# Top-64 threshold in the second attention layer: pivot margin and the per-head exact fallback

A Trainium2 kernel in raw Bass, reviewed for correctness before it was run.

## The reference

~~~python
import numpy as np
import jax
import jax.numpy as jnp
def _softmax(x, axis=-1):
    return jax.nn.softmax(x, axis=axis)
def _gelu(x):
    return jax.nn.gelu(x, approximate=True)
def _silu(x):
    return jax.nn.silu(x)
def _sigmoid(x):
    return jax.nn.sigmoid(x)
def _layernorm(x, axis=-1, eps=1e-05):
    m = jnp.mean(x, axis=axis, keepdims=True)
    v = jnp.var(x, axis=axis, keepdims=True)
    return (x - m) / jnp.sqrt(v + eps)
def _scatter_add(tgt, idx, src, axis=0):
    return tgt.at[idx].add(src)
def _segment_sum(src, seg, n):
    return jax.ops.segment_sum(src, seg, n)
kernel_name = 'mk_sandwich_d2_jaxref_r8_ad9cd8'
def setup_inputs(seed: int=0):
    np.random.seed(seed)
    _w = jnp.asarray
    def _L0_attn_setup():
        import jax, jax.numpy as jnp
        import numpy as np
        B, S, E, H = (4, 512, 128, 16)
        D = E // H
        def _phi(x):
            return jax.nn.elu(x) + 1.0
        key = jax.random.key(seed)
        k1, k2, k3 = jax.random.split(key, 3)
        x = jax.random.normal(k1, (B, S, E), dtype=jnp.float32)
        W_qkv = jax.random.normal(k2, (E, 3 * E), dtype=jnp.float32) * E ** (-0.5)
        b_qkv = jnp.zeros((3 * E,), dtype=jnp.float32)
        W_proj = jax.random.normal(k3, (E, E), dtype=jnp.float32) * E ** (-0.5)
        b_proj = jnp.zeros((E,), dtype=jnp.float32)
        return {'x': x, 'W_qkv': W_qkv, 'b_qkv': b_qkv, 'W_proj': W_proj, 'b_proj': b_proj}
    _L0_attn_in = _L0_attn_setup()
    def _L0_ffn_setup():
        import jax, jax.numpy as jnp
        import numpy as np
        B, S, D_MODEL, D_FF, E, R, TOP_K = (4, 256, 128, 512, 8, 16, 2)
        key = jax.random.key(seed)
        ks = jax.random.split(key, 9)
        sd = 1.0 / np.sqrt(D_MODEL)
        return {'hidden_states': jax.random.normal(ks[0], (B, S, D_MODEL), jnp.float32), 'wi': jax.random.normal(ks[1], (D_FF, D_MODEL), jnp.float32) * sd, 'bi': jax.random.normal(ks[2], (D_FF,), jnp.float32) * 0.01, 'wo': jax.random.normal(ks[3], (D_MODEL, D_FF), jnp.float32) * (1.0 / np.sqrt(D_FF)), 'bo': jax.random.normal(ks[4], (D_MODEL,), jnp.float32) * 0.01, 'lora_A': jax.random.normal(ks[5], (E, R, D_MODEL), jnp.float32) * sd, 'lora_B': jax.random.normal(ks[6], (E, D_FF, R), jnp.float32) * 0.02, 'gate_w': jax.random.normal(ks[7], (E, D_MODEL), jnp.float32) * sd, 'gate_b': jax.random.normal(ks[8], (E,), jnp.float32) * 0.01}
    _L0_ffn_in = _L0_ffn_setup()
    def _L1_attn_setup():
        import jax, jax.numpy as jnp
        import numpy as np
        B, N, DIM = (2, 256, 128)
        H, DH = (16, 64)
        M = 16
        K = 64
        SCALE = DH ** (-0.5)
        NEG_INF = -jnp.inf
        key = jax.random.key(seed)
        ks = jax.random.split(key, 9)
        s = 0.02
        return {'x': jax.random.normal(ks[0], (B, N, DIM), jnp.float32), 'Wq': jax.random.normal(ks[1], (DIM, H * DH), jnp.float32) * s, 'Wkv': jax.random.normal(ks[2], (DIM, 2 * H * DH), jnp.float32) * s, 'Wo': jax.random.normal(ks[3], (H * DH, DIM), jnp.float32) * s, 'bo': jnp.zeros((DIM,), jnp.float32), 'pre_proj': jax.random.normal(ks[4], (H, H), jnp.float32), 'post_proj': jax.random.normal(ks[5], (H, H), jnp.float32), 'mem_k': jax.random.normal(ks[6], (H, M, DH), jnp.float32), 'mem_v': jax.random.normal(ks[7], (H, M, DH), jnp.float32)}
    _L1_attn_in = _L1_attn_setup()
    def _L1_ffn_setup():
        import jax, jax.numpy as jnp
        import numpy as np
        H = 128
        I = 256
        E = 8
        B, S = (2, 512)
        EPS = 1e-05
        INIT = 0.02
        def _layernorm(x, w, b):
            mu = jnp.mean(x, axis=-1, keepdims=True)
            var = jnp.mean(jnp.square(x - mu), axis=-1, keepdims=True)
            return (x - mu) * jax.lax.rsqrt(var + EPS) * w + b
        key = jax.random.key(seed)
        ks = jax.random.split(key, 9)
        return {'hidden_states': jax.random.normal(ks[0], (B, S, H), jnp.float32), 'ln_w': jnp.ones((H,), jnp.float32), 'ln_b': jnp.zeros((H,), jnp.float32), 'router_w': jax.random.normal(ks[1], (H, E), jnp.float32) * INIT, 'gate_w': jax.random.normal(ks[2], (E, H, I), jnp.float32) * INIT, 'up_w': jax.random.normal(ks[3], (E, H, I), jnp.float32) * INIT, 'down_w': jax.random.normal(ks[4], (E, I, H), jnp.float32) * INIT, 'sh_gate': jax.random.normal(ks[5], (H, I), jnp.float32) * INIT, 'sh_up': jax.random.normal(ks[6], (H, I), jnp.float32) * INIT, 'sh_down': jax.random.normal(ks[7], (I, H), jnp.float32) * INIT}
    _L1_ffn_in = _L1_ffn_setup()
    _d = {'L0_attn_x': _L0_attn_in['x'], 'L0_attn_W_qkv': _L0_attn_in['W_qkv'], 'L0_attn_b_qkv': _L0_attn_in['b_qkv'], 'L0_attn_W_proj': _L0_attn_in['W_proj'], 'L0_attn_b_proj': _L0_attn_in['b_proj'], 'L0_ffn_wi': _L0_ffn_in['wi'], 'L0_ffn_bi': _L0_ffn_in['bi'], 'L0_ffn_wo': _L0_ffn_in['wo'], 'L0_ffn_bo': _L0_ffn_in['bo'], 'L0_ffn_lora_A': _L0_ffn_in['lora_A'], 'L0_ffn_lora_B': _L0_ffn_in['lora_B'], 'L0_ffn_gate_w': _L0_ffn_in['gate_w'], 'L0_ffn_gate_b': _L0_ffn_in['gate_b'], 'L1_attn_Wq': _L1_attn_in['Wq'], 'L1_attn_Wkv': _L1_attn_in['Wkv'], 'L1_attn_Wo': _L1_attn_in['Wo'], 'L1_attn_bo': _L1_attn_in['bo'], 'L1_attn_pre_proj': _L1_attn_in['pre_proj'], 'L1_attn_post_proj': _L1_attn_in['post_proj'], 'L1_attn_mem_k': _L1_attn_in['mem_k'], 'L1_attn_mem_v': _L1_attn_in['mem_v'], 'L1_ffn_ln_w': _L1_ffn_in['ln_w'], 'L1_ffn_ln_b': _L1_ffn_in['ln_b'], 'L1_ffn_router_w': _L1_ffn_in['router_w'], 'L1_ffn_gate_w': _L1_ffn_in['gate_w'], 'L1_ffn_up_w': _L1_ffn_in['up_w'], 'L1_ffn_down_w': _L1_ffn_in['down_w'], 'L1_ffn_sh_gate': _L1_ffn_in['sh_gate'], 'L1_ffn_sh_up': _L1_ffn_in['sh_up'], 'L1_ffn_sh_down': _L1_ffn_in['sh_down']}
    _x0 = _d['L0_attn_x']
    _d['L0_attn_x'] = jax.random.normal(jax.random.fold_in(jax.random.key(seed), 1), (1, 2048, 128), dtype=_x0.dtype)
    del _x0
    return _d
def reference(L0_attn_x, L0_attn_W_qkv, L0_attn_b_qkv, L0_attn_W_proj, L0_attn_b_proj, L0_ffn_wi, L0_ffn_bi, L0_ffn_wo, L0_ffn_bo, L0_ffn_lora_A, L0_ffn_lora_B, L0_ffn_gate_w, L0_ffn_gate_b, L1_attn_Wq, L1_attn_Wkv, L1_attn_Wo, L1_attn_bo, L1_attn_pre_proj, L1_attn_post_proj, L1_attn_mem_k, L1_attn_mem_v, L1_ffn_ln_w, L1_ffn_ln_b, L1_ffn_router_w, L1_ffn_gate_w, L1_ffn_up_w, L1_ffn_down_w, L1_ffn_sh_gate, L1_ffn_sh_up, L1_ffn_sh_down):
    def _L0_attn_ref(x, W_qkv, b_qkv, W_proj, b_proj):
        import jax, jax.numpy as jnp
        import numpy as np
        B, S, E, H = (4, 512, 128, 16)
        D = E // H
        def _phi(x):
            return jax.nn.elu(x) + 1.0
        b, s, _ = x.shape
        qkv = (x @ W_qkv + b_qkv).reshape(b, s, 3, H, D)
        q, k, v = (qkv[:, :, 0], qkv[:, :, 1], qkv[:, :, 2])
        pq, pk = (_phi(q), _phi(k))
        kv = jnp.einsum('bshd,bshm->bhmd', pk, v)
        z = 1.0 / (jnp.einsum('bshd,bhd->bsh', pq, pk.sum(axis=1)) + 1e-06)
        attn = jnp.einsum('bshd,bhmd,bsh->bshm', pq, kv, z)
        attn = attn.reshape(b, s, H * D)
        _proj = attn @ W_proj + b_proj
        return attn
    def _L0_ffn_ref(hidden_states, wi, bi, wo, bo, lora_A, lora_B, gate_w, gate_b):
        import jax, jax.numpy as jnp
        import numpy as np
        B, S, D_MODEL, D_FF, E, R, TOP_K = (4, 256, 128, 512, 8, 16, 2)
        logits = jnp.einsum('bsd,ed->bse', hidden_states, gate_w) + gate_b
        scores = jax.nn.softmax(logits, axis=-1)
        top_v, top_i = jax.lax.top_k(scores, TOP_K)
        val_sum = top_v.sum(axis=-1)
        out = jnp.zeros_like(hidden_states)
        for e in range(E):
            count = (top_i == e).sum(axis=-1).astype(hidden_states.dtype)
            gate = count * val_sum
            inter = jnp.einsum('bsd,fd->bsf', hidden_states, wi) + bi + jnp.einsum('bsr,fr->bsf', jnp.einsum('bsd,rd->bsr', hidden_states, lora_A[e]), lora_B[e])
            h = jax.nn.relu(inter)
            expert_out = jnp.einsum('bsf,df->bsd', h, wo) + bo
            out = out + gate[..., None] * expert_out
        return out
    def _L1_attn_ref(x, Wq, Wkv, Wo, bo, pre_proj, post_proj, mem_k, mem_v):
        import jax, jax.numpy as jnp
        import numpy as np
        B, N, DIM = (2, 256, 128)
        H, DH = (16, 64)
        M = 16
        K = 64
        SCALE = DH ** (-0.5)
        NEG_INF = -jnp.inf
        b, n, _ = x.shape
        q = (x @ Wq).reshape(b, n, H, DH).transpose(0, 2, 1, 3)
        kv = x @ Wkv
        k, v = jnp.split(kv, 2, axis=-1)
        k = k.reshape(b, n, H, DH).transpose(0, 2, 1, 3)
        v = v.reshape(b, n, H, DH).transpose(0, 2, 1, 3)
        k = jnp.concatenate([jnp.broadcast_to(mem_k, (b, H, M, DH)), k], axis=2)
        v = jnp.concatenate([jnp.broadcast_to(mem_v, (b, H, M, DH)), v], axis=2)
        j = n + M
        dots = jnp.einsum('bhid,bhjd->bhij', q, k) * SCALE
        dots = jnp.einsum('bhij,hk->bkij', dots, pre_proj)
        causal = jnp.triu(jnp.ones((n, j), bool), j - n + 1)
        dots = jnp.where(causal, NEG_INF, dots)
        topk_vals = jax.lax.top_k(dots, K)[0]
        thresh = topk_vals[..., -1:]
        dots = jnp.where(dots < thresh, NEG_INF, dots)
        attn = jax.nn.softmax(dots, axis=-1)
        out = jnp.einsum('bhij,bhjd->bhid', attn, v)
        out = out.transpose(0, 2, 1, 3).reshape(b, n, H * DH)
        return out @ Wo + bo
    def _L1_ffn_ref(hidden_states, ln_w, ln_b, router_w, gate_w, up_w, down_w, sh_gate, sh_up, sh_down):
        import jax, jax.numpy as jnp
        import numpy as np
        H = 128
        I = 256
        E = 8
        B, S = (2, 512)
        EPS = 1e-05
        INIT = 0.02
        def _layernorm(x, w, b):
            mu = jnp.mean(x, axis=-1, keepdims=True)
            var = jnp.mean(jnp.square(x - mu), axis=-1, keepdims=True)
            return (x - mu) * jax.lax.rsqrt(var + EPS) * w + b
        b, s, h = hidden_states.shape
        normed = _layernorm(hidden_states, ln_w, ln_b)
        xf = normed.reshape(-1, h)
        logits = xf @ router_w
        top_idx = jnp.argmax(logits, axis=-1)
        top_score = jax.nn.sigmoid(jnp.max(logits, axis=-1))
        def body(acc, ew):
            g, u, d, e = ew
            w = jnp.where(top_idx == e, top_score, 0.0)[:, None]
            xe = xf * w
            hmid = jax.nn.silu(xe @ g) * (xe @ u)
            return (acc + hmid @ d, None)
        routed, _ = jax.lax.scan(body, jnp.zeros_like(xf), (gate_w, up_w, down_w, jnp.arange(E)))
        shared = jax.nn.silu(xf @ sh_gate) * (xf @ sh_up) @ sh_down
        moe_out = (routed + shared).reshape(b, s, h)
        return hidden_states + moe_out
    x = L0_attn_x
    x = x + _layernorm(_L0_attn_ref(_layernorm(x, axis=-1), L0_attn_W_qkv, L0_attn_b_qkv, L0_attn_W_proj, L0_attn_b_proj), axis=-1)
    x = x + _layernorm(_L0_ffn_ref(_layernorm(x, axis=-1), L0_ffn_wi, L0_ffn_bi, L0_ffn_wo, L0_ffn_bo, L0_ffn_lora_A, L0_ffn_lora_B, L0_ffn_gate_w, L0_ffn_gate_b), axis=-1)
    x = x + _layernorm(_L1_attn_ref(_layernorm(x, axis=-1), L1_attn_Wq, L1_attn_Wkv, L1_attn_Wo, L1_attn_bo, L1_attn_pre_proj, L1_attn_post_proj, L1_attn_mem_k, L1_attn_mem_v), axis=-1)
    x = x + _layernorm(_L1_ffn_ref(_layernorm(x, axis=-1), L1_ffn_ln_w, L1_ffn_ln_b, L1_ffn_router_w, L1_ffn_gate_w, L1_ffn_up_w, L1_ffn_down_w, L1_ffn_sh_gate, L1_ffn_sh_up, L1_ffn_sh_down), axis=-1)
    return x
_drawn_inputs = setup_inputs
def setup_inputs(seed=0):
    import zlib
    import numpy as np
    out = dict(_drawn_inputs(seed))
    spreads = {'L0_attn_b_qkv': (0.0, 0.1),
     'L0_attn_b_proj': (0.0, 0.1),
     'L1_attn_bo': (0.0, 0.1),
     'L1_ffn_ln_w': (1.0, 0.6),
     'L1_ffn_ln_b': (0.0, 0.8)}
    factors = {'L0_ffn_bi': 7.699,
     'L0_ffn_bo': 5.639,
     'L0_ffn_gate_b': 26.596,
     'L1_ffn_router_w': 8.0,
     'L1_ffn_gate_w': 8.0,
     'L1_ffn_up_w': 8.0,
     'L1_ffn_down_w': 8.0,
     'L1_ffn_sh_gate': 8.0,
     'L1_ffn_sh_up': 8.0,
     'L1_ffn_sh_down': 8.0}
    for name, (base, spread) in spreads.items():
        noise = np.random.default_rng([zlib.crc32(name.encode()), seed]).standard_normal(out[name].shape)
        drawn = base * np.exp(spread * noise) if base else spread * noise
        out[name] = jnp.asarray(drawn.astype(out[name].dtype))
    for name, factor in factors.items():
        out[name] = (out[name] * factor).astype(out[name].dtype)
    return out
~~~

## The kernel before

This version passed the check below.

Parts that the change does not touch are left out, as marked.

~~~python
from contextlib import ExitStack
import concourse.bass as bass
from concourse import mybir
ALU = mybir.AluOpType
ACT = mybir.ActivationFunctionType
AX = mybir.AxisListType
F32 = mybir.dt.float32
P = 128
TOK = 2048
NT = TOK // P
E0 = 8
FF = 512
H1, DH, MEM, TOPK = 16, 64, 16, 64
INNER = H1 * DH
UNITS = NT * H1
WIDE = MEM + TOK
FI = 256
EPS = 1e-5
LOW = 2.0 ** -30
FILL = -1.0
NS = 3
SC = 1024
BIG_ = 2.0 ** 90
RANGE = 60000.0
NEAR = 2.0 ** -11
CH = 16
HALF = 2.0 ** 23
CUT = 56
CONSTS = 4 + 2 * E0 + 9
GU = 4
NG = UNITS // GU
F16 = mybir.dt.float16
BF16 = mybir.dt.bfloat16
_INS = ['L0_attn_x', 'L0_attn_W_qkv', 'L0_attn_b_qkv', 'L0_ffn_wi', 'L0_ffn_bi', 'L0_ffn_wo', 'L0_ffn_bo',
        'L0_ffn_lora_A', 'L0_ffn_lora_B', 'L0_ffn_gate_w', 'L0_ffn_gate_b', 'L1_attn_Wq', 'L1_attn_Wkv', 'L1_attn_Wo',
        'L1_attn_bo', 'L1_attn_pre_proj', 'L1_attn_mem_k', 'L1_attn_mem_v', 'L1_ffn_ln_w', 'L1_ffn_ln_b',
        'L1_ffn_router_w', 'L1_ffn_gate_w', 'L1_ffn_up_w', 'L1_ffn_down_w', 'L1_ffn_sh_gate', 'L1_ffn_sh_up',
        'L1_ffn_sh_down']
def wide(t):
    return MEM + P * (t + 1)
def slots(t):
    return -(-P * (t + 1) // SC)
def lists(row, n, c):
    k = n // 64 + (4 * c < n % 64)
    return bass.AP(tensor=row.tensor, offset=row.offset + 4 * c, ap=[list(row.ap[0]), [64, k], [1, 4]])
class Fills:
    def __init__(self):
        self.names, self.engine = [], []
    def add(self, name, engine):
        self.names.append(name)
        self.engine.append(engine)
    def index(self, name):
        return self.names.index(name)
    def drained(self, n):
        return self.engine[:n + 1].count(self.engine[n])
def plan_fills():
    f = Fills()
    for b in range(4):
        f.add(("h", 0, b), "act")
    for b in range(8):
        f.add(("kv", b), "act")
    for b in range(4):
        f.add(("q", b), "dve")
    f.add("kvsum", "dve")
    for b in range(8):
        f.add(("att", b), "dve")
    for n in ("wi", "wo", "loraB", "loraA_gate"):
        f.add(n, "act")
    for b in range(4):
        f.add(("h", 1, b), "act")
    f.add("logit0", "dve")
    for b in range(4):
        f.add(("lowrank", b), "dve")
    for k in range(2):
        for b in range(4):
            f.add(("pick", k, b), "act")
    for b in range(4):
        for n in range(8):
            f.add(("mid", b, n), "act")
        f.add(("ffn0", b), "dve")
    for b in range(6):
        f.add(("wqkv", b), "act")
    f.add("memk", "act")
    f.add("memv", "act")
    f.add("memscore", "act")
    for g in range(4):
        f.add(("G", g), "act")
    for b in range(4):
        f.add(("h", 2, b), "act")
    for g in range(4):
        f.add(("M", g), "act")
    for g in range(4):
        f.add(("MV", g), "act")
    return f
def plan_slots():
    names = [("q", 0, 0, 0)]
    for k in range(NG):
        names.append(("m", k, 0, 0))
        for i in range(GU):
            if i == GU - 1 and k + 1 < NG:
                names.append(("q", k + 1, 0, 0))
            names += [("s", k, i, c) for c in range(slots(k // 4))]
    return names
def plan_turns():
    names = []
    for k in range(NG):
# ... lines 107 to 126 left out
def build(nc, out, x, Wqkv, bqkv, wi, bi, wo, bo0, loraA, loraB, gate_w, gate_b, Wq, Wkv, Wo, bo1, pre, mem_k, mem_v,
          ln_w, ln_b, router_w, gw1, uw1, dw1, shg, shu, shd):
    fills, ffills = plan_fills(), plan_ffn1()
    with ExitStack() as ctx:
        def sb(name, shape, dt=F32):
            return ctx.enter_context(nc.sbuf_tensor(name, shape, dt))
        def sem(name):
            return ctx.enter_context(nc.semaphore(name))
        X = sb("X", [P, NT, P])
        Y = sb("Y", [P, NT, P])
        hT = sb("hT", [P, TOK])
        R = sb("R", [P, (NS * GU + 2) * WIDE])
        WP = sb("WP", [P, 4096])
        G = sb("G", [P, H1, P])
        Mk = sb("Mk", [P, H1 * MEM])
        qT = sb("qT", [P, 2, GU, P])
        M = sb("M", [P, H1, P])
        MV = sb("MV", [2 * GU * MEM, 2, 512])
# ... lines 145 to 148 left out
        W16 = sb("W16", [P, 2, 8 * CH * GU], F16)
        r9 = sb("r9", [P, GU, 9])
        hit = sb("hit", [P, GU, 9])
        place = sb("place", [P, 9])
        top = sb("top", [P, GU])
        negm = sb("negm", [P, 2, GU])
        piv = sb("piv", [P, GU])
        cutt = sb("cutt", [P, GU])
        cutb = sb("cutb", [P, 2, GU])
        cnt = sb("cnt", [P, 2, GU])
        idx = sb("idx", [P, GU])
        thr = sb("thr", [P, GU])
        tie = sb("tie", [P, GU])
        full = sb("full", [P, 2])
        doubt = sb("doubt", [32, 4 * GU])
        doubts = sb("doubts", [32, 2, 32])
        flag = sb("flag", [1, 1], mybir.dt.int32)
        rden = sb("rden", [P, GU])
        bob = sb("bob", [P, P])
# ... lines 168 to 185 left out
        SA = R[:, 0:16512]
        BIG = R[:, 16512:16512 + 12288]
        w0 = WP[:, :]
        PT = WP[:, 0:2048].rearrange("p (r c) -> p r c", r=4)
        ACC = WP[:, 2048:4096].rearrange("p (t c) -> p t c", t=NT)
# ... lines 191 to 228 left out
        S = R[:, 0:NS * GU * WIDE].rearrange("p (r i n) -> p r i n", r=NS, i=GU)
        A = R[:, NS * GU * WIDE:(NS * GU + 2) * WIDE].rearrange("p (r n) -> p r n", r=2)
        F = sb("F", [P, GU, WIDE], BF16)
# ... lines 232 to 239 left out
        XS = BIG[:, 6144:8192].rearrange("p (t c) -> p t c", t=NT)
        WkS = BIG[:, 4096:4096 + 8192].rearrange("p (r c k n) -> p r c k n", r=2, c=8, k=4)
        banks = [ctx.enter_context(nc.psum_tensor(f"bank{n}", [P, 2, 512] if n < 4 and n % 2 == 0 else [P, 512], F32))
# ... lines 243 to 314 left out
        def _(pool):
# ... lines 316 to 330 left out
            pool.affine_select(out=ident[:, :], in_=ident[:, :], compare_op=ALU.not_equal, fill=1.0, base=0,
                               pattern=[[-1, P]], channel_multiplier=1).then_inc(s_const, 1)
            pool.affine_select(out=cmask, in_=cmask, compare_op=ALU.is_ge, fill=FILL, base=0,
                               pattern=[[-1, P]], channel_multiplier=1).then_inc(s_pool, 1)
            b3 = bdm[:, :].rearrange("p (b m) -> p b m", b=16)
# ... lines 336 to 339 left out
            pool.memset(hot[:, :, P - 1:P], 1.0).then_inc(s_const, 1)
            for n, fill in ((0, 0.0), (1, FILL / 2)):
                pool.affine_select(out=full[:, n:n + 1], in_=full[:, n:n + 1], compare_op=ALU.is_ge, fill=fill,
                                   base=MEM + 1 - TOPK, pattern=[[0, 1]], channel_multiplier=1).then_inc(s_const, 1)
# ... lines 344 to 350 left out
            pool.tensor_copy(identb[:, :], ident[:, :]).then_inc(s_const, 1)
            pool.tensor_scalar(nidentb[:, :], ident[:, :], -1.0, None, ALU.mult).then_inc(s_const, 1)
        @block.scalar
        def _(act):
            acts = [0]
            def link(ins):
                acts[0] += 1
                ins.then_inc(s_act, 1)
                act.wait_ge(s_act, acts[0])
            def drain(name, dst, func=ACT.Copy, src=lambda b: b, **kw):
                n = fills.index(name)
                act.wait_ge(s_fill, n + 1)
# ... lines 363 to 369 left out
            act.dma_start(rows[:, 264:392], bo0.rearrange("(a n) -> a n", a=1)).then_inc(s_w0, 16)
            with nc.allow_non_contiguous_dma(reason="bias by feature"):
                act.dma_start(bcol[:, 1:5], bi.rearrange("(f p) -> p f", p=P)).then_inc(s_w0, 16)
            act.dma_start(rw_sb[:, :], router_w).then_inc(s_ln, 16)
# ... lines 374 to 384 left out
            for b in range(4):
                drain(("h", 0, b), hT[:, 512 * b:512 * b + 512])
            for b in range(8):
                drain(("kv", b), kvr[:, 2 * b:2 * b + 2, 0:256], src=lambda k: k.rearrange("p (t c) -> p t c", t=2))
            for n in range(2):
                act.wait_ge(s_phi_in, n + 1)
                act.activation((T1, T2)[n], (T1, T2)[n], ACT.Exp).then_inc(s_phi, 1)
            sqrt(2)
            drain("wi", wiT)
            drain("wo", woT.rearrange("p f d -> p (f d)"))
            drain("loraB", lBT)
            n = fills.index("loraA_gate")
            act.wait_ge(s_fill, n + 1)
# ... lines 398 to 400 left out
            for b in range(4):
                drain(("h", 1, b), hT[:, 512 * b:512 * b + 512])
            act.wait_ge(s_logit, 1)
            act.activation(rt[:, 0], rt[:, 0], ACT.Exp).then_inc(s_exp, 1)
            for k in range(2):
                for b in range(4):
                    drain(("pick", k, b), pickT[:, k, 512 * b:512 * b + 512])
            for b in range(4):
                for n in range(8):
                    if n == 0 and b >= 2:
                        act.wait_ge(s_fill, fills.index(("ffn0", b - 2)) + 1)
                    drain(("mid", b, n), mid[:, b % 2, n, :], ACT.Relu, bias=bcol[:, 1 + n % 4:2 + n % 4])
            for b in range(6):
                drain(("wqkv", b), (WqT, WkT, WvT)[b // 2][:, 4 * (b % 2):4 * (b % 2) + 4, :].rearrange("p c n -> p (c n)"))
            drain("memk", mkT.rearrange("p c m -> p (c m)"), src=lambda k: k[:, 0:P])
            drain("memv", mvT.rearrange("p c m -> p (c m)"), src=lambda k: k[:, 0:P])
            drain("memscore", Mk[:, :], src=lambda k: k[:, 0:H1 * MEM])
            for g in range(4):
                drain(("G", g), G[:, 4 * g:4 * g + 4, :].rearrange("p k n -> p (k n)"))
            sqrt(4)
            sqrt(5)
            for b in range(4):
                drain(("h", 2, b), hT[:, 512 * b:512 * b + 512])
            for g in range(4):
                drain(("M", g), M[:, 4 * g:4 * g + 4, :].rearrange("p h n -> p (h n)"))
            for g in range(4):
                drain(("MV", g), MV[half(g), g // 2, :], src=lambda k: k[0:GU * MEM, :])
            act.wait_ge(s_drain_a, fills.engine.count("act"))
            act.wait_ge(s_const, CONSTS)
# ... lines 430 to 433 left out
            def drain_slot(name):
# ... lines 435 to 441 left out
                elif kind == "m":
                    if k >= NS:
                        act.wait_ge(s_tfill, turned(k - NS))
                        act.wait_ge(s_pm, k - NS + 1)
                    act.activation(S[:, k % NS, :, 0:MEM], src[:, 0:GU * MEM].rearrange("p (i m) -> p i m", i=GU), ACT.Copy)\
                        .then_inc(s_sdrain, 1)
                else:
                    w = min(SC, P * (k // 4 + 1) - SC * c)
                    act.activation(S[:, k % NS, i, MEM + SC * c:MEM + SC * c + w], src[:, 0:w], ACT.Copy)\
                        .then_inc(s_sdrain, 1)
            def drain_scores(k):
# ... lines 453 to 455 left out
            def count_above(k, i):
                u = GU * k + i
                n = wide(k // 4)
                if u:
                    act.wait_ge(s_cnt, u)
                act.wait_ge(s_cut, k + 1)
                act.activation(A[:, 0, 0:n], S[:, k % NS, i, 0:n], ACT.Sign, bias=cutb[:, k % 2, i:i + 1], scale=BIG_,
                               accum_out=cnt[:, k % 2, i:i + 1]).then_inc(s_cnt, 1)
            def exponent(k, i):
                n = wide(k // 4)
                act.wait_ge(s_lose, GU * k + i + 1)
                row = S[:, k % NS, i, 0:n]
                act.activation(row, row, ACT.Exp, bias=negm[:, k % 2, i:i + 1], scale=1.0 / LOW).then_inc(s_prob, 1)
            def drain_turn(k, j):
                n, b = turn_of["p", k, j], blocks_before(k) + j
# ... lines 471 to 485 left out
            for p in range(NG + 1):
                turns = list(range((p - 1) // 4 + 1)) if p >= 1 else []
                if p >= 1:
                    for i in range(GU):
# ... lines 490 to 497 left out
                if p >= 1:
                    for j in turns[7 if p < NG else 3:]:
                        drain_turn(p - 1, j)
                    drain_rest(p - 1)
# ... lines 502 to 526 left out
        def _(pe):
            def open_fill(name):
                n = fills.index(name)
                if n >= 8:
                    m = n - 8
                    pe.wait_ge(s_drain_a if fills.engine[m] == "act" else s_drain_v, fills.drained(m))
                return bank[n % 8]
            def turn_rows(which, count, src):
# ... lines 535 to 701 left out
            def turn(k, j):
# ... lines 703 to 706 left out
                for i in range(GU):
                    if j == 0:
                        pe.wait_ge(s_prob, GU * k + i + 1)
                    blk = slice(MEM + P * j, MEM + P * j + P)
                    pe.transpose(to[:, P * i:P * i + P], S[:, k % NS, i, blk], ident[:, :])
                    last = pe.matmul(to[:, P * i:P * i + P], F[:, i, blk], nidentb[:, :], start=False, stop=True,
                                     skip_group_check=True)
# ... lines 714 to 726 left out
            def values(k):
                t = k // 4
                turn(k, 0)
                for j in range(t + 1):
                    if j < t:
                        turn(k, j + 1)
                    else:
                        turn_memory(k)
                    product(k, j)
            def outputs(k):
# ... lines 737 to 745 left out
                last.then_inc(s_yb, 1)
            def group_scores(k, between=None):
                memories(k)
                scores(k, 0)
                if between is not None:
                    outputs(between)
                scores(k, 1)
# ... lines 753 to 759 left out
            for p in range(NG + 1):
                if p >= 1:
                    values(p - 1)
                if p + 2 < NG:
                    group_scores(p + 2, p - 1 if p >= 1 else None)
                elif p >= 1:
                    outputs(p - 1)
            def open_ffill(name):
                n = ffills.index(name)
                if n >= 8:
                    m = n - 8
                    pe.wait_ge(s_fdrain_a if ffills.engine[m] == "act" else s_fdrain_v, ffills.drained(m))
                return bank[n % 8]
            pe.wait_ge(s_rows, 4)
# ... lines 774 to 792 left out
            def up(n):
                e, b = divmod(n, 4)
                src = (xsT if e < E0 else hT[:, :])[:, 512 * b:512 * b + 512]
                for i in range(2):
                    for kind, w in (("g", gw_sb), ("u", uw_sb)):
# ... lines 798 to 814 left out
        def _(dve):
# ... lines 816 to 823 left out
            def normalize(src, dst):
# ... lines 825 to 830 left out
                dve.wait_ge(s_dve, done[0])
                dve.tensor_scalar(mv[:, :, 1], mv[:, :, 1], EPS, None, ALU.add).then_inc(s_var, 1)
                dve.wait_ge(s_std, norms[0])
                link(dve.reciprocal(rstd[:, :], std[:, :]))
                for t in range(NT):
                    mark(dve.tensor_scalar(dst[:, t, :], src[:, t, :], mv[:, t, 0:1], rstd[:, t:t + 1],
                                           ALU.subtract, ALU.mult))
                dve.wait_ge(s_dve, done[0])
            def drained(name):
# ... lines 840 to 848 left out
            for b in range(4):
                k = drained(("q", b))
                dve.tensor_scalar(pqT[:, 512 * b:512 * b + 512], k, bcol[:, 0:1], None, ALU.add).then_inc(s_drain_v, 1)
            keys = kvr[:, :, 0:P]
            dve.wait_ge(s_drain_a, fills.drained(fills.index(("kv", 7))))
            dve.tensor_scalar(T1r, keys, 0.0, None, ALU.min).then_inc(s_phi_in, 1)
            dve.wait_ge(s_drain_v, 4)
            dve.tensor_scalar(T2, pqT, 0.0, None, ALU.min).then_inc(s_phi_in, 1)
            dve.wait_ge(s_phi, 1)
            dve.scalar_tensor_tensor(out=keys, in0=keys, scalar=0.0, in1=T1r, op0=ALU.max, op1=ALU.add).then_inc(s_pk, 1)
            dve.wait_ge(s_phi, 2)
            dve.scalar_tensor_tensor(out=pqT, in0=pqT, scalar=0.0, in1=T2, op0=ALU.max, op1=ALU.add).then_inc(s_pq, 1)
            k = drained("kvsum")
            dve.wait_ge(s_const, CONSTS)
            mark(dve.tensor_tensor(kvm[:, 0:P], k[:, 0:P], bdm[:, :], ALU.mult))
            dve.tensor_copy(ksum, k[:, P:P + 1]).then_inc(s_drain_v, 1)
            dve.wait_ge(s_drain_v, 5)
            dve.wait_ge(s_dve, done[0])
            dve.tensor_scalar(kvm[:, P:P + 16], bdm[:, :].rearrange("p (b m) -> p b m", b=16)[:, :, 0], ksum, None,
                              ALU.mult).then_inc(s_kvm, 1)
            for b in range(8):
                k = drained(("att", b)).rearrange("p (t c) -> p t c", t=2)
                d = sm[:, 0:4, :].rearrange("p a t -> p (a t)")[:, 0:32].rearrange("p (t h) -> p t h", t=2)
                link(dve.tensor_scalar(d, k[:, :, P:P + 16], 1e-6, None, ALU.add))
                link(dve.reciprocal(d, d))
                dve.tensor_tensor(Y[:, 2 * b:2 * b + 2, :].rearrange("p t (h m) -> p t h m", h=16),
                                  k[:, :, 0:P].rearrange("p t (h m) -> p t h m", h=16), bc(d, 8), ALU.mult)\
                    .then_inc(s_drain_v, 1)
                dve.wait_ge(s_drain_v, 6 + b)
# ... lines 878 to 884 left out
            dve.wait_ge(s_drain_v, fills.drained(fills.index("logit0")))
            link(dve.tensor_reduce(sm[:, 0, :], L, AX.X, ALU.max))
            dve.tensor_tensor(L, L, bc(sm[:, 0, :], E0), ALU.subtract).then_inc(s_logit, 1)
            dve.wait_ge(s_exp, 1)
            link(dve.tensor_reduce(sm[:, 1, :], L, AX.X, ALU.add))
            dve.wait_ge(s_const, CONSTS)
            def first_max(values, best, onehot):
                link(dve.tensor_reduce(best, values, AX.X, ALU.max))
                link(dve.tensor_tensor(tmp, values, bc(best, E0), ALU.is_equal))
                link(dve.tensor_tensor(tmp, tmp, rank8[:, :, :], ALU.mult))
                link(dve.tensor_reduce(sm[:, 7, :], tmp, AX.X, ALU.max))
                link(dve.tensor_tensor(onehot, tmp, bc(sm[:, 7, :], E0), ALU.is_equal))
            first_max(L, sm[:, 2, :], oh1)
            link(dve.scalar_tensor_tensor(out=L, in0=oh1, scalar=-2.0, in1=L, op0=ALU.mult, op1=ALU.add))
            first_max(L, sm[:, 3, :], oh2)
            link(dve.tensor_tensor(sm[:, 2, :], sm[:, 2, :], sm[:, 3, :], ALU.add))
            link(dve.reciprocal(sm[:, 1, :], sm[:, 1, :]))
            link(dve.tensor_tensor(sm[:, 2, :], sm[:, 2, :], sm[:, 1, :], ALU.mult))
            for n in range(2):
                for b in range(4):
                    k = drained(("lowrank", b)).rearrange("p (t e r) -> p t e r", t=4, e=E0)
                    ins = dve.tensor_tensor(pick[:, n, 4 * b:4 * b + 4, :].rearrange("p t (e r) -> p t e r", e=E0), k,
                                            bc((oh1, oh2)[n][:, 4 * b:4 * b + 4, :], MEM), ALU.mult)
                    if n == 1:
                        ins.then_inc(s_drain_v, 1)
                    else:
                        mark(ins)
                dve.wait_ge(s_dve, done[0])
# ... lines 913 to 915 left out
            for b in range(4):
                k = drained(("ffn0", b))
                for i in range(4):
                    t = 4 * b + i
                    ins = dve.tensor_scalar(Y[:, t, :], k[:, P * i:P * i + P], sm[:, 2, t:t + 1], None, ALU.mult)
                    if i < 3:
                        mark(ins)
                ins.then_inc(s_drain_v, 1)
                if b == 1:
                    dve.wait_ge(s_wa, 16 * 9)
                    link(dve.tensor_scalar(pre_b, pre_b, DH ** -0.5 * LOW, None, ALU.mult))
            dve.wait_ge(s_dve, done[0])
            dve.wait_ge(s_drain_v, fills.drained(fills.index(("ffn0", 3))))
            dve.wait_ge(s_drain_a, fills.drained(fills.index("memk")))
            dve.tensor_tensor(mkS, mkT.unsqueeze(2).to_broadcast([P, 8, H1, MEM]), bc(pre_b, MEM), ALU.mult)\
                .then_inc(s_mkS, 1)
            for g in range(4):
                if g >= 2:
                    dve.wait_ge(s_fill, fills.index(("G", g - 2)) + 1)
                for c in range(8):
                    ins = dve.tensor_tensor(WkS[:, g % 2, c], WkT[:, c, :].unsqueeze(1).to_broadcast([P, 4, P]),
                                            bc(pre_b[:, c, 4 * g:4 * g + 4], P), ALU.mult)
                    if c < 7:
                        mark(ins)
                ins.then_inc(s_WkS, 1)
            dve.wait_ge(s_drain_a, fills.drained(fills.index("memv")))
            mark(dve.tensor_copy(sm[:, 4, 0:8], WvT[:, :, P - 1]))
            mark(dve.tensor_copy(sm[:, 5, 0:8], Wo_sb[:, :, P - 1]))
            mark(dve.tensor_copy(sm[:, 6, 0:1], bob[:, P - 1:P]))
            mark(dve.memset(WvZ, 0.0))
            link(dve.memset(mvZ, 0.0))
            for e in range(2):
                own = slice(DH * e, DH * e + DH)
                mark(dve.tensor_tensor(WvZ[own, :, e, :], WvT[own], bc(sm[own, 4, 0:8], P), ALU.subtract))
                for j in range(2):
                    m0 = MEM * (2 * j + e)
                    mark(dve.tensor_copy(mvZ[own, j::2, e, m0:m0 + MEM], mvT[own, j::2, :]))
            mark(dve.tensor_tensor(Wo_sb, Wo_sb, bc(sm[:, 5, 0:8], P), ALU.subtract))
            link(dve.tensor_scalar(bob[:, :], bob[:, :], sm[:, 6, 0:1], None, ALU.subtract))
            dve.sem_inc(s_wv, 1)
            dve.wait_ge(s_WkS, 4)
            dve.wait_ge(s_mkS, 1)
            normalize(Y, T1r)
            link(dve.tensor_tensor(X[:, :, :], X[:, :, :], T1r, ALU.add))
            normalize(X, Y)
            dve.sem_inc(s_rows, 1)
            dve.wait_ge(s_fill, fills.index(("h", 2, 3)) + 1)
            dve.memset(Y[:, :, P - 1:P], 1.0).then_inc(s_ones, 1)
            dve.wait_ge(s_fill, fills.index(("MV", 3)) + 1)
            link(dve.memset(ACC[:, :, P - 1:P], 0.0))
            link(dve.memset(doubts[:, :, :], 0.0))
            def chunks(k, i):
                n = wide(k // 4)
                dve.wait_ge(s_sdrain, last_slot(k, i) + 1)
                for c in range(CH):
                    mark(dve.max(cand[:, :, c, i], lists(S[:, k % NS, i, 0:n], n, c)))
            def pivots(k):
                dve.wait_ge(s_dve, done[0])
                mark(dve.tensor_reduce(top[:, :], cand[:, 0].rearrange("p l u -> p u l"), AX.X, ALU.max))
                link(dve.tensor_scalar(W16[:, 0, :], cand[:, :, :, :].rearrange("p r l u -> p (r l u)"), 1.0 / LOW, -RANGE,
                                       ALU.mult, ALU.max))
                flip, runs = 0, 8
                while runs < TOPK:
                    inner = 8 * CH * GU // (2 * runs)
                    src = W16[:, flip, :].rearrange("p (r h n) -> p r h n", r=runs, h=2)
                    flip = 1 - flip
                    dst = W16[:, flip, :].rearrange("p (h r n) -> p h r n", h=2, r=runs)
                    mark(dve.tensor_tensor(dst[:, 0], src[:, :, 0, :], src[:, ::-1, 1, :], ALU.max))
                    link(dve.tensor_tensor(dst[:, 1], src[:, :, 0, :], src[:, ::-1, 1, :], ALU.min))
                    d = runs // 2
                    while d:
                        src = W16[:, flip, :].rearrange("p (r h n) -> p r h n", h=2, n=d * inner)
                        flip = 1 - flip
                        dst = W16[:, flip, :].rearrange("p (r h n) -> p r h n", h=2, n=d * inner)
                        mark(dve.tensor_tensor(dst[:, :, 0, :], src[:, :, 0, :], src[:, :, 1, :], ALU.max))
                        link(dve.tensor_tensor(dst[:, :, 1, :], src[:, :, 0, :], src[:, :, 1, :], ALU.min))
                        d //= 2
                    runs *= 2
                src = W16[:, flip, :].rearrange("p (r h u) -> p r h u", h=2, u=GU)
                dst = W16[:, 1 - flip, 0:CUT * GU].rearrange("p (r u) -> p r u", u=GU)
                link(dve.tensor_tensor(dst, src[:, 0:CUT, 0, :], src[:, CUT - 1::-1, 1, :], ALU.max))
                link(dve.tensor_reduce(piv[:, :], dst.rearrange("p r u -> p u r"), AX.X, ALU.min))
                mark(dve.tensor_scalar(negm[:, k % 2, :], top[:, :], -1.0 / LOW, None, ALU.mult))
                link(dve.tensor_scalar(cutt[:, :], piv[:, :], -BIG_ * LOW * (1 - NEAR), None, ALU.mult))
                link(dve.scalar_tensor_tensor(out=cutb[:, k % 2, :], in0=piv[:, :], scalar=-BIG_ * LOW * (1 + NEAR),
                                              in1=cutt[:, :], op0=ALU.mult, op1=ALU.max))
                dve.sem_inc(s_cut, 1)
            def below(k, i):
                u, n = GU * k + i, wide(k // 4)
                row = S[:, k % NS, i, 0:n]
                if i == 0:
                    link(dve.tensor_scalar(r9[:, :, 0], cutb[:, k % 2, :], -1.0 / BIG_, None, ALU.mult))
                link(dve.scalar_tensor_tensor(out=A[:, 1, 0:n], in0=row, scalar=r9[:, i, 0:1], in1=row, op0=ALU.is_gt,
                                              op1=ALU.subtract, reverse1=True))
                dve.max(r9[:, i, 1:9], A[:, 1, 0:n]).then_inc(s_eight, 1)
                dve.wait_ge(s_eight, u + 1)
            def threshold(k):
                t = k // 4
                n = wide(t)
                th = thr[:, :]
                dve.wait_ge(s_cnt, GU * k + GU)
                dve.wait_ge(s_eight, GU * k + GU)
                link(dve.tensor_scalar(idx[:, :], cnt[:, k % 2, :], -0.5, TOPK - n / 2 + 0.25, ALU.mult, ALU.add))
                mark(dve.scalar_tensor_tensor(out=tie[:, :], in0=r9[:, :, 1], scalar=-BIG_, in1=cutb[:, k % 2, :],
                                              op0=ALU.mult, op1=ALU.is_le))
                link(dve.tensor_scalar(idx[:, :], idx[:, :], HALF, -HALF, ALU.add, ALU.add))
                link(dve.tensor_tensor(hit[:, :, :], place[:, :].unsqueeze(1).to_broadcast([P, GU, 9]), bc(idx[:, :], 9),
                                       ALU.is_equal))
                link(dve.tensor_tensor(hit[:, :, :], hit[:, :, :], r9[:, :, :], ALU.mult))
                link(dve.tensor_reduce(th, hit[:, :, :], AX.X, ALU.add))
                if t == 0:
                    link(dve.tensor_scalar(th, th, full[:, 0:1], full[:, 1:2], ALU.mult, ALU.add))
                for g in range(4):
                    rows_g = slice(32 * g, 32 * g + 32)
                    mark(dve.scalar_tensor_tensor(out=doubt[:, GU * g:GU * g + GU], in0=th[rows_g, :], scalar=0.0,
                                                  in1=tie[rows_g, :], op0=ALU.is_equal, op1=ALU.max))
                dve.wait_ge(s_dve, done[0])
                link(dve.tensor_reduce(doubts[:, 0, 0:1], doubt[:, :], AX.X, ALU.max))
                link(dve.transpose(doubts[:, 1, :], doubts[:, 0, :]))
                link(dve.tensor_reduce(flag[:, :], doubts[0:1, 1, :], AX.X, ALU.max))
                doubtful = dve.value_load(flag[0:1, 0:1], min_val=0, max_val=1)
                with dve.If(doubtful != 0):
                    for i in range(GU):
                        s_, a_, m_ = S[:, k % NS, i, 0:n], A[:, 1, 0:n], r9[:, i, 1:9]
                        for r in range(8):
                            dve.max(m_, a_ if r else s_)
                            dve.drain()
                            if r < 7:
                                dve.match_replace(a_, m_, a_ if r else s_, 2 * FILL)
                                dve.drain()
                        dve.tensor_copy(thr[:, i:i + 1], m_[:, 7:8])
                        dve.drain()
                for i in range(GU):
                    if i == 0 and k:
                        dve.wait_ge(s_tfill, turned(k - 1))
                    dve.tensor_scalar(F[:, i, 0:n], S[:, k % NS, i, 0:n], thr[:, i:i + 1], 4.0, ALU.is_lt, ALU.mult)\
                        .then_inc(s_lose, 1)
            def memory_weights(k):
                dve.wait_ge(s_prob, GU * k + GU)
                if k:
                    dve.wait_ge(s_tfill, turn_of["m", k - 1, 0] + 1)
                dve.scalar_tensor_tensor(out=Pm[:, :, :], in0=F[:, :, 0:MEM], scalar=1.0, in1=S[:, k % NS, :, 0:MEM],
                                         op0=ALU.is_lt, op1=ALU.mult).then_inc(s_pm, 1)
            def gather_heads(k):
                t, g = divmod(k, 4)
                dve.wait_ge(s_yb, k + 1)
                link(dve.reciprocal(rden[:, :], bank[7].rearrange("p (i c) -> p i c", i=GU)[:, :, P - 1]))
                y = ACC[:, t, 0:P - 1]
                for i in range(GU):
                    ins = dve.scalar_tensor_tensor(out=y, in0=bank[7][:, P * i:P * i + P - 1], scalar=rden[:, i:i + 1],
                                                   in1=bob[:, 0:P - 1] if g == 0 and i == 0 else y, op0=ALU.mult,
                                                   op1=ALU.add)
                    link(ins)
                dve.sem_inc(s_acc, 1)
            for i in range(GU):
                chunks(0, i)
            for p in range(NG + 2):
                if p < NG:
                    pivots(p)
                if 1 <= p <= NG:
                    memory_weights(p - 1)
                if p + 1 < NG:
                    chunks(p + 1, 0)
                    chunks(p + 1, 1)
                if p >= 2:
                    gather_heads(p - 2)
                if p + 1 < NG:
                    chunks(p + 1, 2)
                    chunks(p + 1, 3)
                if p < NG:
                    for i in range(GU):
                        below(p, i)
                    threshold(p)
            normalize(ACC, N1)
            link(dve.tensor_tensor(X[:, :, :], X[:, :, :], N1, ALU.add))
            normalize(X, Y)
            normalize(Y, N1)
            dve.wait_ge(s_ln, 48)
            link(dve.tensor_tensor(N1, N1, lnw[:, 0, :].unsqueeze(1).to_broadcast([P, NT, P]), ALU.mult))
            dve.tensor_tensor(N1, N1, lnw[:, 1, :].unsqueeze(1).to_broadcast([P, NT, P]), ALU.add).then_inc(s_rows, 1)
            n = ffills.index("logit1")
            dve.wait_ge(s_ffill, n + 1)
            dve.tensor_copy(L.rearrange("p t e -> p (t e)"), bank[n % 8][:, 0:NT * E0]).then_inc(s_fdrain_v, 1)
            dve.wait_ge(s_fdrain_v, 1)
            first_max(L, sm[:, 4, :], oh1)
            dve.sem_inc(s_sig_in, 1)
            dve.wait_ge(s_sig, 1)
            dve.tensor_tensor(XS, N1, bc(sm[:, 5, :], P), ALU.mult).then_inc(s_rows, 1)
            def ff(name):
                n = ffills.index(name)
                dve.wait_ge(s_ffill, n + 1)
                return bank[n % 8]
            def hidden(n):
                e, b = divmod(n, 4)
                if n >= 4:
                    dve.wait_ge(s_ffill, ffills.index(("d", *divmod(n - 4, 4))) + 1)
                for i in range(2):
                    dve.wait_ge(s_fdrain_a, ffills.drained(ffills.index(("g", e, b, i))))
                    dve.tensor_tensor(hm[:, n % 4, i, :], sg[:, (2 * n + i) % 4, :], ff(("u", e, b, i)), ALU.mult)\
                        .then_inc(s_fdrain_v, 1)
            def gather(n):
                e, b = divmod(n, 4)
                k = ff(("d", e, b))
                if e:
                    dve.wait_ge(s_fdrain_v, ffills.drained(ffills.index(("d", e - 1, b))))
                if e == E0:
                    yb = Y[:, 4 * b:4 * b + 4, :].rearrange("p t c -> p (t c)")
                    dve.tensor_tensor(yb, k, yb, ALU.add).then_inc(s_fdrain_v, 1)
                    return
                for i in range(4):
                    t = 4 * b + i
                    ins = dve.scalar_tensor_tensor(out=Y[:, t, :], in0=k[:, P * i:P * i + P], scalar=oh1[:, t, e:e + 1],
                                                   in1=Y[:, t, :], op0=ALU.mult, op1=ALU.add)
                    if i < 3:
                        mark(ins)
# ... lines 1131 to 1140 left out
def kernel(**inputs):
# ... lines 1142 to 1146 left out
    for name in _INS:
        a = np.ascontiguousarray(inputs[name])
        arrays[f"in_{name}"] = a
        args.append(nc.dram_tensor(f"in_{name}", a.shape, mybir.dt.from_np(a.dtype), kind="ExternalInput").ap())
    out = nc.dram_tensor("out", (1, TOK, P), F32, kind="ExternalOutput").ap()
# ... lines 1152 to 1154 left out
~~~

## The change

The change widens the margin under the approximate pivot by an absolute amount, `SLACK`, so that pivots near zero, where half precision is coarse, still get a cut safely below them. It also makes the exact fallback finer grained. When a group of four heads has a doubtful row, a new helper `settle` reduces the doubt flags of one head at a time and runs the eight rounds of max and match-replace only for heads that need it.

~~~diff
--- before.py
+++ after.py
@@ -22,8 +22,9 @@
 SC = 1024
 BIG_ = 2.0 ** 90
 RANGE = 60000.0
 NEAR = 2.0 ** -11
+SLACK = 2.0 ** -14
 CH = 16
 HALF = 2.0 ** 23
 CUT = 56
 CONSTS = 4 + 2 * E0 + 9
@@ -995,9 +996,10 @@
                 dst = W16[:, 1 - flip, 0:CUT * GU].rearrange("p (r u) -> p r u", u=GU)
                 link(dve.tensor_tensor(dst, src[:, 0:CUT, 0, :], src[:, CUT - 1::-1, 1, :], ALU.max))
                 link(dve.tensor_reduce(piv[:, :], dst.rearrange("p r u -> p u r"), AX.X, ALU.min))
                 mark(dve.tensor_scalar(negm[:, k % 2, :], top[:, :], -1.0 / LOW, None, ALU.mult))
-                link(dve.tensor_scalar(cutt[:, :], piv[:, :], -BIG_ * LOW * (1 - NEAR), None, ALU.mult))
+                link(dve.tensor_scalar(cutt[:, :], piv[:, :], -BIG_ * LOW * (1 - NEAR), BIG_ * LOW * SLACK,
+                                       ALU.mult, ALU.add))
                 link(dve.scalar_tensor_tensor(out=cutb[:, k % 2, :], in0=piv[:, :], scalar=-BIG_ * LOW * (1 + NEAR),
                                               in1=cutt[:, :], op0=ALU.mult, op1=ALU.max))
                 dve.sem_inc(s_cut, 1)
             def below(k, i):
@@ -1008,8 +1010,25 @@
                 link(dve.scalar_tensor_tensor(out=A[:, 1, 0:n], in0=row, scalar=r9[:, i, 0:1], in1=row, op0=ALU.is_gt,
                                               op1=ALU.subtract, reverse1=True))
                 dve.max(r9[:, i, 1:9], A[:, 1, 0:n]).then_inc(s_eight, 1)
                 dve.wait_ge(s_eight, u + 1)
+            def settle(k, i):
+                n = wide(k // 4)
+                dve.tensor_reduce(doubts[:, 0, 0:1], doubt[:, i::GU], AX.X, ALU.max)
+                dve.drain()
+                dve.transpose(doubts[:, 1, :], doubts[:, 0, :])
+                dve.drain()
+                link(dve.tensor_reduce(flag[:, :], doubts[0:1, 1, :], AX.X, ALU.max))
+                row, rest, m_ = S[:, k % NS, i, 0:n], A[:, 1, 0:n], r9[:, i, 1:9]
+                with dve.If(dve.value_load(flag[0:1, 0:1], min_val=0, max_val=1) != 0):
+                    for r in range(8):
+                        dve.max(m_, rest if r else row)
+                        dve.drain()
+                        if r < 7:
+                            dve.match_replace(rest, m_, rest if r else row, 2 * FILL)
+                            dve.drain()
+                    dve.tensor_copy(thr[:, i:i + 1], m_[:, 7:8])
+                    dve.drain()
             def threshold(k):
                 t = k // 4
                 n = wide(t)
                 th = thr[:, :]
@@ -1035,17 +1054,9 @@
                 link(dve.tensor_reduce(flag[:, :], doubts[0:1, 1, :], AX.X, ALU.max))
                 doubtful = dve.value_load(flag[0:1, 0:1], min_val=0, max_val=1)
                 with dve.If(doubtful != 0):
                     for i in range(GU):
-                        s_, a_, m_ = S[:, k % NS, i, 0:n], A[:, 1, 0:n], r9[:, i, 1:9]
-                        for r in range(8):
-                            dve.max(m_, a_ if r else s_)
-                            dve.drain()
-                            if r < 7:
-                                dve.match_replace(a_, m_, a_ if r else s_, 2 * FILL)
-                                dve.drain()
-                        dve.tensor_copy(thr[:, i:i + 1], m_[:, 7:8])
-                        dve.drain()
+                        settle(k, i)
                 for i in range(GU):
                     if i == 0 and k:
                         dve.wait_ge(s_tfill, turned(k - 1))
                     dve.tensor_scalar(F[:, i, 0:n], S[:, k % NS, i, 0:n], thr[:, i:i + 1], 4.0, ALU.is_lt, ALU.mult)\
~~~

## The check

The check is the build for the chip, then a run in the instruction-level simulator with its race detector on. The run must end, and the outputs must be finite and agree with the reference within bounds. The ways it can end:

A. it passes
B. a data race: two accesses to the same memory (SBUF, PSUM or DRAM) that nothing orders, a PSUM bank conflict among them
C. a semaphore race: a wait that different increments can meet, or an increment or clear that is not ordered with a wait and can change what the wait sees
D. deadlock or hang: instructions wait on each other for ever, whether the build finds the cycle, the simulator stops, or the run times out
E. NaN or inf turns up in an output or on the way
F. wrong values: finite, but they differ from the reference by more than the check allows
G. a read of memory that was never written or still holds another tile's data, or an access out of bounds
H. the build refuses the kernel: no space, an operand or instruction that the hardware rules do not allow, or a check of the builder such as low-precision accumulation
I. the chip stops the program with an error

## The review, before the run

**Semaphore counts across the conditional (least trust).** `link` and `mark` are cut out of the listing. Their uses (`dve.wait_ge(s_dve, done[0])` after runs of `mark`, `link` on every dependent pair) show what they do. They raise the Python counter `done[0]` at build time and attach an increment of `s_dve` to the instruction, and `link` also waits for that count. That is sound only for instructions that always execute, or where the path that skips them adds the same increments.

The old fallback inside `with dve.If(doubtful != 0):` ordered itself with `dve.drain()` alone and never touched `s_dve`. The new `settle` contains `link(dve.tensor_reduce(flag[:, :], doubts[0:1, 1, :], AX.X, ALU.max))`, and it is called four times inside that same `If`.

- Building one `threshold(k)` raises `done[0]` by 4 for these links.
- If the branch is taken, all four reduces run and the counts agree. The link precedes the inner `If`, so the inner outcome does not matter.
- If the branch is not taken, `s_dve` gets none of the four, yet every later wait is built for a value 4 higher.

Following the first trip in which `doubtful` is 0, say k = 0:

- The F writes after the `If` increment only `s_lose`, so they go through.
- At p = 1, `pivots(1)` opens with `dve.wait_ge(s_dve, done[0])`. Everything issued so far sums to `done[0] - 4`.
- The Vector queue is in order and no other engine is seen to increment `s_dve`, so the wait cannot be met.
- `s_cut` never reaches 2, so ScalarE stops in `count_above(1, 0)`. TensorE then starves.

**Is the branch taken in all 64 groups?** Only that would hide the shortfall in every later wait. A row is doubtful when `th == 0` or `tie` holds.

- The pivot is the 56th candidate. For rows with at least 64 valid entries, `idx` falls outside 0..8 only if more than eight further values lie above the cut, through chunk overflow or the margin.
- The 16 chunks interleave positions in runs of four and keep eight values each, so losing more than eight of the top values is rare.
- `tie` needs a remaining value exactly equal to the cut.
- Rows with fewer than 64 valid entries get `th = FILL / 2`, which is nonzero.

Most groups should therefore skip the branch, and the wider margin does not change that.

**Pivot margin.** With `SLACK`, the cut is `LOW * min(piv*(1-NEAR) - 2^-14, piv*(1+NEAR))`. It is below the pivot for either sign and near zero. With logits of a few tenths, 6e-5 admits far less than one extra value per row on average, so the eight spare ranks hold. A clamped pivot of -60000 still gives a cut far above `FILL`. Safe.

**Shapes in `settle`.** `doubt` stores head i of row group g at column `GU*g + i`, so `doubt[:, i::GU]` picks the four columns of head i. The transpose stays 32 by 32, and only row 0 of its output is read. `doubts` was cleared once, so its unused columns are defined. Safe.

**Buffers inside the taken branch.** Drains separate the reduce from the transpose and the transpose from the flag reduce. The link separates the flag write from `value_load`. `A[:, 1]`, `r9` and `thr` are used as in the previous version, and heads are settled one after another on the same engine. The next write of `flag` follows two drains. Safe.

**S against other engines.** `count_above` reads the rows, and `threshold` waits for `s_cnt` first. `exponent` overwrites a row only after `s_lose`, which follows the `If`. PSUM use and the F handover through `s_tfill` are unchanged.

**Build.** There are now two levels of `If` and up to five register loads per group instead of one. Each value is consumed at once, so a refusal is possible but unlikely.

**Numerics.** Heads without doubt keep the `thr` from the pivot path, which is already exact for them. Settled heads get the 64th maximum as before.

Chances: A 3%, B 1%, C 2%, D 90%, E 0.5%, F 1%, G 0.5%, H 1.5%, I 0.5%.

Forecast: D

## The result

The version deadlocked.

~~~text
DeadlockException: Deadlock detected!
simulate(): machine quiescent with 29 timeline(s) still parked — deadlock:
  core 0 I-16270: parked on SemWait { wait: SyncWait { sync_type: semaphore, id: 107, ant_name: Some("s_dve"), wait_mode: sem_ge_imm, wait_value: Some(528), wait_reg: None }, receive_overhead_ns: 7 }
  core 0 I-16271: parked on DeviceAcquire { device: Engine { engine: DVE, component: WAIT_STAGE }, role: OTHER, parts: DeviceParts { mask: 65535, mode: 0 } }
  core 0 I-16273: parked on DeviceAcquire { device: Engine { engine: DVE, component: WAIT_STAGE }, role: OTHER, parts: DeviceParts { mask: 65535, mode: 0 } }
  core 0 I-16274: parked on DeviceAcquire { device: Engine { engine: DVE, component: WAIT_STAGE }, role: OTHER, parts: DeviceParts { mask: 65535, mode: 0 } }
  core 0 I-16276: parked on DeviceAcquire { device: Engine { engine: DVE, component: WAIT_STAGE }, role: OTHER, parts: DeviceParts { mask: 65535, mode: 0 } }
  core 0 I-16277: parked on DeviceAcquire { device: Engine { engine: DVE, component: WAIT_STAGE }, role: OTHER, parts: DeviceParts { mask: 65535, mode: 0 } }
  core 0 I-16279: parked on DeviceAcquire { device: Engine { engine: DVE, component: WAIT_STAGE }, role: OTHER, parts: DeviceParts { mask: 65535, mode: 0 } }
  core 0 I-16280: parked on DeviceAcquire { device: Engine { engine: DVE, component: WAIT_STAGE }, role: OTHER, parts: DeviceParts { mask: 65535, mode: 0 } }
  core 0 I-16282: parked on DeviceAcquire { device: Engine { engine: DVE, component: WAIT_STAGE }, role: OTHER, parts: DeviceParts { mask: 65535, mode: 0 } }
  core 0 I-16288: parked on DeviceAcquire { device: Engine { engine: DVE, component: ISSUE_QUEUE }, role: OTHER, parts: DeviceParts { mask: 65535, mode: 0 } }
  core 0 I-396: parked on DeviceAcquire { device: Engine { engine: Activation, component: WAIT_STAGE }, role: OTHER, parts: DeviceParts { mask: 65535, mode: 0 } }
  core 0 I-396: parked on SemWait { wait: SyncWait { sync_type: semaphore, id: 133, ant_name: Some("s_cut"), wait_mode: sem_ge_imm, wait_value: Some(2), wait_reg: None }, receive_overhead_ns: 8 }
  core 0 I-398: parked on DeviceAcquire { device: Engine { engine: Activation, component: WAIT_STAGE }, role: OTHER, parts: DeviceParts { mask: 65535, mode: 0 } }
  core 0 I-42506: parked on SemWait { wait: SyncWait { sync_type: semaphore, id: 96, ant_name: Some("barrier_Pool_Activation_PE_DVE_SP_gather"), wait_mode: sem_ge_imm, wait_value: Some(4), wait_reg: None }, receive_overhead_ns: 8 }
  core 0 I-5695: parked on DeviceAcq
~~~

## The repair

A later version passed the same check. Against the failing version:

~~~diff
--- before.py
+++ after.py
@@ -1011,19 +1011,20 @@
                                               op1=ALU.subtract, reverse1=True))
                 dve.max(r9[:, i, 1:9], A[:, 1, 0:n]).then_inc(s_eight, 1)
                 dve.wait_ge(s_eight, u + 1)
             def settle(k, i):
                 n = wide(k // 4)
                 dve.tensor_reduce(doubts[:, 0, 0:1], doubt[:, i::GU], AX.X, ALU.max)
                 dve.drain()
                 dve.transpose(doubts[:, 1, :], doubts[:, 0, :])
                 dve.drain()
-                link(dve.tensor_reduce(flag[:, :], doubts[0:1, 1, :], AX.X, ALU.max))
+                dve.tensor_reduce(flag[:, :], doubts[0:1, 1, :], AX.X, ALU.max)
+                dve.drain()
                 row, rest, m_ = S[:, k % NS, i, 0:n], A[:, 1, 0:n], r9[:, i, 1:9]
                 with dve.If(dve.value_load(flag[0:1, 0:1], min_val=0, max_val=1) != 0):
                     for r in range(8):
                         dve.max(m_, rest if r else row)
                         dve.drain()
                         if r < 7:
                             dve.match_replace(rest, m_, rest if r else row, 2 * FILL)
                             dve.drain()
                     dve.tensor_copy(thr[:, i:i + 1], m_[:, 7:8])
~~~

## Why

**The fault.** `settle` is called only inside `with dve.If(doubtful != 0):` in `threshold`, and it contains this line:

`link(dve.tensor_reduce(flag[:, :], doubts[0:1, 1, :], AX.X, ALU.max))`

The bodies of the Vector engine's `link` and `mark` are left out. Their uses (`dve.wait_ge(s_dve, done[0])` after runs of `mark`), and the like-named ScalarE `link` that is printed, show the pattern. The Python counter `done[0]` rises when the kernel is built, whether or not the instruction runs. The increment of `s_dve` happens only when the instruction runs.

**The arithmetic.** Building one `threshold(k)` calls `settle` four times (`GU = 4`), so `done[0]` rises by 4 for these reduces. If the outer branch is taken, all four run, because each stands before the inner `If`, and the counts agree. If it is not taken, `s_dve` misses four increments, and every later wait on `s_dve` is built for a value at least four too high.

**Order in the Vector stream.**
1. `pivots(0)` ends with `dve.sem_inc(s_cut, 1)`, so `s_cut` is 1.
2. `chunks(1, 0)` to `chunks(1, 3)`, the four `below(0, i)` and `threshold(0)` follow.
3. If `threshold(0)` skips its branch, the four writes of `F` still go through. They wait on no `s_dve` value and increment `s_lose`.
4. `pivots(1)` opens with `dve.wait_ge(s_dve, done[0])`, the first `s_dve` wait after the branch.

The waiter stands after the four skipped reduces, whose increments it needs. No other engine is seen to raise `s_dve`, and everything on this engine that could still raise it stands behind the wait in an in-order queue, so the wait can never be met.

**The message.** A Vector instruction is parked on `s_dve` for `wait_value: Some(528)`, with further Vector instructions behind it in `WAIT_STAGE` and `ISSUE_QUEUE`. An Activation instruction is parked on `s_cut` for 2. That is `act.wait_ge(s_cut, k + 1)` with k = 1, and the chain on `s_cnt` makes it `count_above(1, 0)`. Its holder is the `dve.sem_inc(s_cut, 1)` at the end of `pivots(1)`, after the parked `s_dve` wait. The Vector engine therefore stopped after the end of `pivots(0)` and before the end of `pivots(1)`. A taken branch in `threshold(0)` gives no shortfall there, so the branch was skipped.

**The repair.** It replaces the linked reduce by a plain `dve.tensor_reduce(flag[:, :], ...)` followed by `dve.drain()`. No instruction in this branch then raises `done[0]` or `s_dve`, so the count is the same on both paths. The drain keeps the order that the link gave, between the write of `flag` and the `value_load`. The PSUM page of the Trainium skill says that a drain waits until the engine is fully idle. This is a cure, and it is how the old fallback ordered itself.

The repair changes nothing else. `SLACK`, the per-head reduce of `doubt[:, i::GU]` and the nested `If` all stand in the version that passed, so none of them is enough to cause the failure.

**Not settled.** The message prints the awaited 528 but not the value that `s_dve` had reached, and lines are left out, so the gap of four is computed and not observed. The list of parked items is cut off, so TensorE's place is not shown. Nor does the pass show whether any group entered `settle`.

## On a chip

Yes. The wait is data dependent but unsatisfiable once a group skips the branch, and the skill's page "Debugging Trainium Hangs" names unsatisfiable semaphore waits as a cause of hangs, which end in an execution timeout. That rests on the skill page and on the code; no chip run is shown.

## The review in hindsight

The review was right, and its deciding step was: "If the branch is not taken, `s_dve` gets none of the four, yet every later wait is built for a value 4 higher." It compared the old fallback, which used only `dve.drain()`, with the new `link` inside the same `If`.

It then followed the shortfall to a named wait: "`pivots(1)` opens with `dve.wait_ge(s_dve, done[0])`". It predicted that `s_cut` would never reach 2 and that ScalarE would stop in `count_above(1, 0)`. The message shows both the parked `s_dve` wait and the Activation wait on `s_cut` for 2.

It also asked whether the branch might be taken in every group, which would have hidden the fault, and judged that unlikely from the doubt condition. The remark that TensorE then starves is plausible, but the printed part of the message does not show it.

## What to carry to other kernels

When an instruction moves under a run-time `If`, check whether its helper advances a build-time count of semaphore increments. Compare the increments on the taken and the skipped path with the value that the first wait after the branch asks for. Inside such a branch, order same-engine steps with an explicit drain instruction, as the repair does, or give both paths the same increments. The version with the drain passed the simulator check, which does not show that its branch was entered; the other form is not run.
